# A change to a kernel

A Trainium2 kernel in raw Bass. Each change is traced through the code before it is run; then its result is given, and at the end why.

## The inputs

From the reference program:

~~~python
kernel_name = 'mk_decoder_preln_d2_seqx_r4_165c09'
~~~

The reference program's inputs, by name, type and shape:

~~~text
x: float32 [16, 128, 256]
ctx_1024: float32 [16, 128, 256]
itok_Bx1xSx1_0_63: int32 [16, 1, 128, 1]
mask_BxSxS2_bf0: bool [16, 128, 128]
L0_attn_qk: float32 [256, 256]
L0_attn_ov: float32 [256, 256]
L0_xattn_Wq: float32 [256, 256]
L0_xattn_bq: float32 [256]
L0_xattn_Wk: float32 [256, 256]
L0_xattn_bk: float32 [256]
L0_xattn_Wv: float32 [256, 256]
L0_xattn_bv: float32 [256]
L0_ffn_w_router: float32 [256, 16]
L0_ffn_b_router: float32 [16]
L0_ffn_w1: float32 [1024, 256]
L0_ffn_b1: float32 [1024]
L0_ffn_w2: float32 [256, 1024]
L0_ffn_b2: float32 [256]
L1_attn_w_qkv: float32 [768, 256]
L1_attn_b_qkv: float32 [768]
L1_attn_w_o: float32 [256, 256]
L1_attn_b_o: float32 [256]
L1_xattn_ln_q_w: float32 [256]
L1_xattn_ln_q_b: float32 [256]
L1_xattn_w_q: float32 [256, 256]
L1_xattn_b_q: float32 [256]
L1_xattn_ln_k_w: float32 [256]
L1_xattn_ln_k_b: float32 [256]
L1_xattn_w_k: float32 [256, 256]
L1_xattn_b_k: float32 [256]
L1_xattn_ln_v_w: float32 [256]
L1_xattn_ln_v_b: float32 [256]
L1_xattn_w_v: float32 [256, 256]
L1_xattn_b_v: float32 [256]
L1_xattn_ln_o_w: float32 [256]
L1_xattn_ln_o_b: float32 [256]
L1_xattn_w_o: float32 [256, 256]
L1_xattn_b_o: float32 [256]
L1_ffn_gate_weight: float32 [8, 256]
L1_ffn_w_gate: float32 [8, 128, 256]
L1_ffn_w_up: float32 [8, 128, 256]
L1_ffn_w_down: float32 [8, 256, 128]
L1_ffn_ws_gate: float32 [256, 256]
L1_ffn_ws_up: float32 [256, 256]
L1_ffn_ws_down: float32 [256, 256]
~~~

## The kernel

This version passes the check below. Parts that the changes do not touch are left out, as marked.

~~~python
from contextlib import ExitStack
import numpy as np
import concourse.bass as bass
from concourse import mybir
P = 128
F32 = mybir.dt.float32
BF16 = mybir.dt.bfloat16
F16 = mybir.dt.float16
U8 = mybir.dt.uint8
I32 = mybir.dt.int32
ALU = mybir.AluOpType
ACT = mybir.ActivationFunctionType
AX = mybir.AxisListType
B, S, D = 16, 128, 256
C = D // P
H, DH = 16, 16
PAIRS = B // 2
T = 2 * S
NB, BLOCK, TOPB = 16, 64, 4
FF = NB * BLOCK // P
E, EI, SHI = 8, 128, 256
SH = SHI // P
TOPE = 2
ROUTE_SCALE = 2.5
EPS = 1e-5
SLOTS = TOPE * B * S
TILES = SLOTS // P + E - 1
# ... lines 28 to 34 stand in the diff
                  ("gv", C), ("go", C), ("even", 1), ("odd", 1), ("place", B), ("lane", 1)):
    VEC[_name] = (sum(n for _, n in VEC.values()), _n)
NVEC = sum(n for _, n in VEC.values())
# ... lines 38 to 43 left out
def program(nc, x, ctxT, ctx, tokq, tokk, mask, ident, causal, expand, vec, rows, lnb, before, blank,
# ... lines 45 to 47 left out
    with stack:
# ... lines 49 to 52 left out
        X = sb("X", [P, B, D])
        idn = sb("idn", [P, P])
# ... lines 55 to 64 left out
        mb0 = sb("mb0", [P, B, S], BF16)
        mb1 = sb("mb1", [P, B, S], BF16)
# ... lines 67 to 76 left out
        Wx = sb("Wx", [P, 4, C, D])
        Wg = sb("Wg", [P, C, E])
        Wdown = sb("Wdown", [P, E * D])
        Wsg, Wsu, Wsd = sb("Wsg", [P, C, SHI]), sb("Wsu", [P, C, SHI]), sb("Wsd", [P, SH, D])
# ... lines 81 to 86 left out
        two = range(2)
# ... lines 88 to 96 left out
        bank = {n: stack.enter_context(nc.psum_tensor(n, [P, 512], F32)) for n in names}
        filled = {n: sem(f"filled_{n}") for n in names}
        drained = {n: sem(f"drained_{n}") for n in names}
# ... lines 100 to 110 left out
        pr0 = [sb(f"pr0{r}", [P, 2, S]) for r in two]
        pT0 = [sb(f"pT0{r}", [P, 2, S]) for r in two]
# ... lines 113 to 146 left out
        sgt = [pT0[1][:, r, :] for r in two]
# ... lines 148 to 151 left out
        routed = [t.rearrange("p (k d) -> p k d", k=2) for t in flat]
# ... lines 153 to 156 left out
        ls = sb("ls", [P, 2, E + 8 - TOPE])
        tops5 = sb("tops5", [P, 2, 8])
        kept5 = sb("kept5", [P, 2, E + 8 - TOPE])
        top = sb("top", [P, 2, 8])
        tops = sb("tops", [P, 2, 8])
        kept = sb("kept", [P, 2, NB + 8 - TOPB])
# ... lines 163 to 169 stand in the diff
        eg, eg1 = sb("eg", [P, 2, E]), sb("eg1", [P, 2, E])
        best = sb("best", [P, B, 8])
        den, dene, deni = sb("den", [P, B]), sb("dene", [P, B]), sb("deni", [P, B])
        share, comb = sb("share", [P, B, TOPE]), sb("comb", [P, B, TOPE])
# ... lines 174 to 179 left out
        slot_of = sb("slot_of", [P, PAIRS, 2, TOPE], I32)
# ... lines 181 to 191 left out
        def sems(names):
            return [sem(n) for n in names.split()]
        s_x0, s_x1, s_const, s_mask, s_out = sems("s_x0 s_x1 s_const s_mask s_out")
        s_ct, s_cx = sems("s_ct0 s_ct1"), sems("s_cx0 s_cx1")
        s_w = [sem(f"s_w{f}") for f in range(6)]
        s_small, s_zero, s_ones, s_bf, s_eq, s_mb, s_folded = sems("s_small s_zero s_ones s_bf s_eq s_mb s_folded")
        st_done, mv_done, ve_done, rstd_done, xn_done = sems("st_done mv_done ve_done rstd_done xn_done")
        xadd, xmid, heads_added = sems("xadd xmid heads_added")
        mx0_done, nmx0_done, sm0_done, ri0_done = sems("mx0_done nmx0_done sm0_done ri0_done")
        mx_done, ri_done, kM_done = sems("mx_done ri_done kM_done")
        cst_done, cmv_done, cve_done, crs_done = sems("cst_done cmv_done cve_done crs_done")
        rc_done, rk_done, rq_done = sems("rc_done rk_done rq_done")
        hst_done, hmv_done, hve_done, hrs_done = sems("hst_done hmv_done hve_done hrs_done")
        lmx_done, lsh_done, le_done, top_done, tops_done, kept_done, nm_done = sems(
            "lmx_done lsh_done le_done top_done tops_done kept_done nm_done")
        st5_done, mv5_done, ve5_done, rstd5_done, xn5_done, eg1_done, ls_done = sems(
            "st5_done mv5_done ve5_done rstd5_done xn5_done eg1_done ls_done")
        top5_done, tops5_done, kept5_done, picked_done, counted_done = sems(
            "top5_done tops5_done kept5_done picked_done counted_done")
        spots_done, first_done, one_done, slot_done = sems("spots_done first_done one_done slot_done")
        den_done, dene_done, deni_done, share_done, comb_done = sems(
# ... lines 213 to 219 stand in the diff
        s_yt = [sem(f"s_yt{r}") for r in range(4)]
        s_routed = [sem(f"s_routed{b}") for b in range(B)]
        sg_done = sem("sg_done")
# ... lines 223 to 229 stand in the diff
        def whole(W):
            return 0 <= W < 5 * PAIRS
# ... lines 232 to 242 left out
        spot = {}
        def begin(ring, *what):
            k, names = turns[ring], RINGS[ring]
            turns[ring] = k + 1
            spot[what] = names[k % len(names)], k // len(names) + 1
            return spot[what]
        def full(*what):
            b, n = spot[what]
            return filled[b], n
        def emptied(*what):
            b, n = spot[what]
            return drained[b], n
# ... lines 255 to 269 left out
        def _(pe):
            mm, tr = nc.tensor.matmul, nc.tensor.transpose
# ... lines 272 to 335 left out
            def scores(U, j):
# ... lines 337 to 349 left out
                for c in range(C):
                    for b, strip in sides:
                        last = mm(bank[b][:, c * T:(c + 1) * T], qT[U % 2][strip, c, j * S:(j + 1) * S],
                                  kM[U % 2][strip, c, j, :, :], start=masks is None, stop=True,
                                  skip_group_check=True)
# ... lines 355 to 470 left out
            def query4(W):
                b, n = begin("pj", "q", W)
                pe.wait_ge(drained[b], n - 1)
                pe.wait_ge(*emptied("xT", W))
# ... lines 475 to 489 left out
            def output4(U):
                b, n = begin("pj", "o", U)
                pe.wait_ge(drained[b], n - 1)
                pe.wait_ge(*emptied("hT", U))
                along_tokens(b, hdT[U % 2], Wx[:, 3])
            def turn5(p):
                b, n = begin("pj", "xT5", p)
                pe.wait_ge(drained[b], n - 1)
                pe.wait_ge(xn5_done, p + 1)
                turn_pair(b, xn[p % 4])
            def gate(p):
                b, n = begin("pj", "g", p)
                pe.wait_ge(drained[b], n - 1)
                pe.wait_ge(*emptied("xT5", p))
                along_tokens(b, kept_xT[p], Wg, E)
            def rank(p):
                b, n = begin("pj", "rank", p)
                pe.wait_ge(drained[b], n - 1)
                pe.wait_ge(picked_done, p + 1)
                pe.wait_ge(counted_done, 2 * p + 1)
                chosen = picked[p % 2]
                mm(bank[b][:, 0:2 * E], strict[:], chosen[:].rearrange("p j e -> p (j e)"), start=True, stop=False,
                   skip_group_check=True)
                mm(bank[b][:, 0:2 * E], ones[:], over(counted[:, p, :], 2), start=False, stop=False,
                   skip_group_check=True)
                mm(bank[b][:, E:2 * E], ones[:], chosen[:, 0, :], start=False, stop=True,
                   skip_group_check=True).then_inc(filled[b], 1)
            def totals():
                b, n = begin("pj", "totals")
                pe.wait_ge(drained[b], n - 1)
                pe.wait_ge(counted_done, 2 * PAIRS + 1)
                mm(bank[b][:, 0:E], ones[:], counted[:, PAIRS, :], start=True, stop=True).then_inc(filled[b], 1)
            def shared_up(p, e):
                b, n = begin("sc", "e", p, e)
                pe.wait_ge(drained[b], n - 1)
                if e == 0:
                    pe.wait_ge(*emptied("xT5", p))
                for i, w in enumerate((Wsg, Wsu)):
                    for c in range(C):
# ... lines 529 to 541 stand in the diff
                pe.wait_ge(drained[b], n - 1)
                pe.wait_ge(s_xt[t % 6], 16 * (t // 6 + 1))
                for c in range(C):
                    last = tr(bank[b][:, c * P:(c + 1) * P], xt[t % 6][:, c * P:(c + 1) * P], idn[:])
                last.then_inc(filled[b], 1)
            def expert_up(t, at):
                b, n = begin("sc", "gu", t)
                pe.wait_ge(drained[b], n - 1)
                pe.wait_ge(*emptied("xt", t))
                for c in range(C):
                    last = mm(bank[b][:, 0:2 * EI], xtT[t % 3][:, c * P:(c + 1) * P], Wgu[:, c, bass.ds(at, 2 * EI)],
                              start=c == 0, stop=c == C - 1)
                last.then_inc(filled[b], 1)
            def turn_hidden(t):
                b, n = begin("pj", "ht", t)
                pe.wait_ge(drained[b], n - 1)
                pe.wait_ge(*emptied("gu", t))
                tr(bank[b][:, 0:P], ht[t % 3], idn[:]).then_inc(filled[b], 1)
            def expert_down(t, at):
                b, n = begin("ov", "y", t)
                pe.wait_ge(drained[b], n - 1)
                pe.wait_ge(*emptied("ht", t))
                mm(bank[b][:, 0:D], htT[t % 3], Wdown[:, bass.ds(at, D)], start=True, stop=True).then_inc(filled[b], 1)
            def half(U, j):
# ... lines 566 to 577 left out
                (part0, part2)[j](U)
# ... lines 579 to 582 left out
            def dense(U, m):
                if stage(U) == 2:
                    if stage(U - 1) == 2:
                        down2(U - 1, m)
# ... lines 587 to 593 stand in the diff
                    query0(U + 1)
                elif f == 1:
# ... lines 596 to 602 left out
                if late(U, 35) is not None:
                    gate(late(U, 35))
                if late(U, 36) is not None:
                    rank(late(U, 36))
# ... lines 607 to 636 left out
            def part2(U):
                f = stage(U + 1)
                if f == 1:
                    value1(U + 1)
                elif f == 3:
                    value3(U + 1)
                elif f == 4:
# ... lines 644 to 651 stand in the diff
                    center(2)
            def part3(U):
# ... lines 654 to 669 left out
                if late(U, 34) is not None:
                    turn5(late(U, 34))
                if U == FOLD:
                    fold(3)
                if U == FOLD + 2:
                    center(3)
                if attends(U):
                    turn_probs(U, 7)
            pe.wait_ge(s_const, 48)
            for U in range(-3, UNITS + 2):
                if U == -1:
                    pe.wait_ge(s_w[0], 32)
                if U == PAIRS - 1:
                    pe.wait_ge(s_w[1], 64)
                if U == PAIRS:
# ... lines 685 to 693 left out
                if U == 4 * PAIRS - 2:
                    for i in range(4):
                        pe.wait_ge(*emptied("center", i))
                    pe.wait_ge(s_mb, 2)
                if U == 4 * PAIRS + 2:
# ... lines 699 to 704 stand in the diff
            for t in range(-2, TILES + 2):
                if 0 <= t < TILES:
# ... lines 707 to 710 left out
                    turn_tile(t + 2)
                if 0 <= t - 2:
# ... lines 713 to 726 stand in the diff
            def stats(src, b, s_b, n):
                for j in two:
# ... lines 729 to 735 left out
            def normalise(dst, src, m, s, done):
                for j in two:
                    last = v.tensor_scalar(dst[:, j, :], src(j), m[:, j, 0:1], s[:, j:j + 1],
                                           ALU.subtract, ALU.mult)
                last.then_inc(done, 1)
            def x_stats(W):
# ... lines 742 to 746 left out
                else:
                    dve.wait_ge(*emptied({1: "o0", 3: "y2", 4: "o", 5: "o"}[f], W - PAIRS))
                stats(lambda j: xs(p, j), bst[W % 2], st_done, W)
                averages(mv[W % 2], bst[W % 2], mv_done)
            def x_norm(W):
                p = W % PAIRS
                dve.wait_ge(rstd_done, W + 1)
                normalise(xn[W % 4], lambda j: xs(p, j), mv[W % 2], rstd[W % 2], xn_done)
            def softmax0(U):
# ... lines 756 to 758 left out
                v.tensor_tensor(sh[r][:], bank[b][:, 0:T].rearrange("p (j s) -> p j s", j=2),
                                over(caus[:], 2), ALU.add).then_inc(drained[b], 1)
                dve.wait_ge(drained[b], n)
                v.tensor_reduce(mx0[r][:], sh[r][:], AX.X, ALU.max).then_inc(mx0_done, 1)
                dve.wait_ge(mx0_done, U + 1)
                v.tensor_scalar(nmx[r][:], mx0[r][:], -1.0 / 16.0, None, ALU.mult).then_inc(nmx0_done, 1)
# ... lines 765 to 775 left out
            def maxima(U, n):
                b, k = spot["s", U, n]
                dve.wait_ge(filled[b], k)
                v.tensor_reduce(mx[n % 4][:], four(b), AX.X, ALU.max, negate=True).then_inc(mx_done, 1)
# ... lines 780 to 891 left out
            def norm5(p):
                dve.wait_ge(rstd5_done, p + 1)
                if p >= 4:
                    dve.wait_ge(s_scatter[p % 4], 64)
                v.tensor_copy(xw[p % 4][:, :, D + 1:WIDE], vecs[:, VEC["place"][0] + 2 * p:VEC["place"][0] + 2 * p + 2]
                              .unsqueeze(2))
                normalise(xn[p % 4], lambda j: xs(p, j), mv5[p % 2], rstd5[p % 2], xn5_done)
            def choose(p):
                dve.wait_ge(*emptied("g", p))
                v.tensor_scalar(eg1[:], eg[:], 3.0e38, 1.0, ALU.min, ALU.add).then_inc(eg1_done, 1)
                dve.wait_ge(eg1_done, p + 1)
                v.reciprocal(ls[:, :, 0:E], eg1[:]).then_inc(ls_done, 1)
                dve.wait_ge(ls_done, p + 1)
                for j in two:
                    last = v.max(best[:, 2 * p + j, :], ls[:, j, :])
                last.then_inc(top5_done, 1)
                dve.wait_ge(top5_done, p + 1)
                v.tensor_copy(tops5[:, :, 0:TOPE], best[:, 2 * p:2 * p + 2, 0:TOPE]).then_inc(tops5_done, 1)
                dve.wait_ge(tops5_done, p + 1)
                for j in two:
                    last = v.match_replace(kept5[:, j, :], tops5[:, j, :], ls[:, j, :], -2.0)
                last.then_inc(kept5_done, 1)
                dve.wait_ge(kept5_done, p + 1)
                dve.wait_ge(counted_done, max(2 * p - 1, 0))
                v.tensor_scalar(picked[p % 2][:], kept5[:, :, 0:E], -1.5, None, ALU.is_lt).then_inc(picked_done, 1)
            def settle(p):
                b, n = spot["rank", p]
                dve.wait_ge(filled[b], n)
                v.tensor_tensor(spots[:], bank[b][:, 0:2 * E].rearrange("p (j e) -> p j e", j=2), picked[p % 2][:],
                                ALU.mult).then_inc(drained[b], 1)
                dve.wait_ge(drained[b], n)
                for j in two:
                    last = v.scalar_tensor_tensor(first[:, j, :], ls[:, j, 0:E], best[:, 2 * p + j, 0:1], spots[:, j, :],
                                                  ALU.is_equal, ALU.mult)
                last.then_inc(first_done, 1)
                v.tensor_reduce(both[:], spots[:], AX.X, ALU.add).then_inc(one_done, 1)
                dve.wait_ge(first_done, p + 1)
                v.tensor_reduce(one[:], first[:], AX.X, ALU.max).then_inc(one_done, 1)
                dve.wait_ge(one_done, 2 * p + 2)
                v.tensor_tensor(slot_of[:, p, :, 1], both[:], one[:], ALU.subtract).then_inc(slot_done, 1)
                v.tensor_copy(slot_of[:, p, :, 0], one[:]).then_inc(slot_done, 1)
                v.tensor_copy(xw[p % 4][:, :, D:D + 1], one[:].unsqueeze(2)).then_inc(slot_done, 1)
            def table():
                b, n = spot["totals",]
                dve.wait_ge(filled[b], n)
                v.tensor_tensor(cnt[:], bank[b][:, 0:E], R("region"), ALU.subtract).then_inc(drained[b], 1)
                dve.wait_ge(drained[b], n)
                v.tensor_tensor(over_step, along(cnt[:], REGION // P), over(R("steps"), E), ALU.is_gt).then_inc(step_done, 1)
                dve.wait_ge(step_done, 1)
                v.tensor_reduce(many[:], over_step, AX.X, ALU.add).then_inc(many_done, 1)
                dve.wait_ge(many_done, 1)
                v.tensor_tensor(over_upto, over(many[:], E), R("upto").rearrange("p (a e) -> p a e", a=E),
                                ALU.mult).then_inc(upto_done, 1)
                dve.wait_ge(upto_done, 1)
                v.tensor_reduce(reach[:], over_upto, AX.X, ALU.add).then_inc(reach_done, 1)
                dve.wait_ge(reach_done, 1)
                v.tensor_tensor(behind, over(reach[:, 0:E - 1], TILES), along(R("tile"), E - 1),
                                ALU.is_le).then_inc(behind_done, 1)
                dve.wait_ge(behind_done, 1)
                v.tensor_reduce(who, behind, AX.X, ALU.add).then_inc(who_done, 1)
                v.tensor_tensor(tiles_behind, behind, over(many[:, 0:E - 1], TILES), ALU.mult).then_inc(behind_done, 1)
                dve.wait_ge(who_done, 1)
                v.tensor_scalar(who_at, who, float(D), None, ALU.mult).then_inc(tab_done, 1)
                v.scalar_tensor_tensor(base, who, float(REGION), R("tile128"), ALU.mult, ALU.add).then_inc(base_done, 1)
                dve.wait_ge(behind_done, 2)
                v.tensor_reduce(gone, tiles_behind, AX.X, ALU.add).then_inc(base_done, 1)
                dve.wait_ge(base_done, 2)
                v.scalar_tensor_tensor(row, gone, -float(P), base, ALU.mult, ALU.add).then_inc(row_done, 1)
                dve.wait_ge(row_done, 1)
                v.tensor_copy(row_at, row).then_inc(tab_done, 1)
                v.tensor_scalar(lane_row, row, V("lane"), None, ALU.add).then_inc(tab_done, 1)
            def shares():
                v.tensor_tensor(den[:], best[:, :, 0], best[:, :, 1], ALU.add).then_inc(den_done, 1)
                dve.wait_ge(den_done, 1)
                v.tensor_scalar(dene[:], den[:], 1e-20, None, ALU.add).then_inc(dene_done, 1)
# ... lines 967 to 969 left out
                v.tensor_tensor(share[:], best[:, :, 0:TOPE], along(deni[:], TOPE), ALU.mult).then_inc(share_done, 1)
                dve.wait_ge(share_done, 1)
                v.tensor_scalar(comb[:], share[:], ROUTE_SCALE, None, ALU.mult).then_inc(comb_done, 1)
            def shared_gated(p, e):
# ... lines 974 to 985 stand in the diff
                dve.wait_ge(sgt_done, t + 1)
                v.tensor_tensor(ht[t % 3], sgt[t % 2], bank[b][:, EI:2 * EI], ALU.mult).then_inc(drained[b], 1)
            def hidden_turned(t):
                b, n = spot["ht", t]
                dve.wait_ge(filled[b], n)
                v.tensor_copy(htT[t % 3], bank[b][:, 0:P]).then_inc(drained[b], 1)
            def tile_out(t):
                b, n = spot["y", t]
# ... lines 994 to 997 left out
            def targets(t):
                dve.wait_ge(s_xt[t % 6], 16 * (t // 6 + 1))
                v.scalar_tensor_tensor(ids[:, t:t + 1], xt[t % 6][:, D:D + 1], lane_row[:, t:t + 1],
                                       xt[t % 6][:, D + 1:WIDE], ALU.not_equal, ALU.add).then_inc(ids_done, 1)
            def routed_added(p, b, k):
                if k == 0:
                    dve.wait_ge(s_routed[b], 16)
                else:
                    dve.wait_ge(half_added[p], b % 2 + 1)
                v.scalar_tensor_tensor(X[:, b, :], routed[b][:, k, :], comb[:, b, k:k + 1], X[:, b, :], ALU.mult,
                                       ALU.add).then_inc((half_added, added)[k][p], 1)
            def half(U, j):
# ... lines 1010 to 1018 left out
                (part0, part2)[j](U)
                if f in ATT:
                    copy_probs(U, 4 * j)
                dense(U, 2 * j + 1)
                (part1, part3)[j](U)
# ... lines 1024 to 1030 stand in the diff
                if stage(U + 1) == 2:
                    router_logits(U + 1)
                if stage(U + 1) == 4:
                    biased(U + 1, 0)
                if late(U, 36) is not None:
                    settle(late(U, 36))
# ... lines 1037 to 1040 left out
            def part1(U):
# ... lines 1042 to 1048 left out
                    copy_probs(U, 2)
                if stage(U - 1) == 4:
# ... lines 1051 to 1056 stand in the diff
                    unfolded(1)
                if U == FOLD + 2:
                    centered(1)
                if attends(U):
                    copy_probs(U, 3)
            def part2(U):
                if stage(U + 1) in (1, 3):
                    values(U + 1)
                if stage(U + 1) == 2:
# ... lines 1066 to 1073 stand in the diff
                    centered(2)
            def part3(U):
                if stage(U + 2) == 4:
# ... lines 1077 to 1087 left out
                if U == FOLD + 2:
                    centered(3)
# ... lines 1090 to 1096 stand in the diff
                if stage(U) == 2:
                    ctx_stats(U % PAIRS)
            def alone1(U):
# ... lines 1100 to 1103 left out
                if U == -1:
                    dve.wait_ge(s_const, 48)
                    for i in two:
                        o = VEC[f"bq{i}"][0]
                        v.tensor_scalar(bq[i][:], vecs[:, o:o + C], (0.25, 0.0625)[i], None, ALU.mult)
                    v.tensor_copy(idnb[:], idn[:]).then_inc(s_bf, 1)
                if U == 2:
                    dve.wait_ge(s_mask, 48)
                    v.tensor_scalar(mb0[:], mask8, NEG, None, ALU.mult).then_inc(s_mb, 1)
                if U == 3:
                    v.tensor_tensor(mb1[:], tk, along(tq[:], S), ALU.not_equal).then_inc(s_eq, 1)
                if U == 4:
                    dve.wait_ge(s_eq, 1)
                    v.scalar_tensor_tensor(mb1[:], mb1[:], NEG, over(caus[:], B), ALU.mult, ALU.add).then_inc(s_mb, 1)
# ... lines 1118 to 1121 left out
                    dve.wait_ge(s_w[2], 64)
                    v.tensor_copy(expb[:], expd).then_inc(s_bf, 1)
# ... lines 1124 to 1129 stand in the diff
                    hidden_gated(t)
                if 0 <= t - 2:
# ... lines 1132 to 1135 left out
                    targets(t)
            def pair_added(p):
# ... lines 1138 to 1155 stand in the diff
            def copy_out(dst, *what, scale=1.0):
                b, n = spot[what]
# ... lines 1158 to 1162 left out
            def exps0(U):
                r = U % 2
                act.wait_ge(nmx0_done, U + 1)
                for j in two:
                    last = a(pr0[r][:, j, :], sh[r][:, j, :], ACT.Exp, bias=nmx[r][:, j:j + 1], scale=1.0 / 16.0,
                             accum_out=rsum[r][:, j:j + 1])
                last.then_inc(sm0_done, 1)
            def exps(U, n):
                b, k = spot["s", U, n]
                act.wait_ge(mx_done, 8 * att(U) + n + 1)
                for i in range(4):
                    last = a(pr[n % 4][:, i, :], bank[b][:, i * S:(i + 1) * S], ACT.Exp, bias=mx[n % 4][:, i:i + 1])
# ... lines 1175 to 1185 left out
            def hidden2(U, c):
                b, n = spot["h", U, c]
                act.wait_ge(filled[b], n)
                a(hT[U % 2][:, c, :], bank[b][:, 0:T], ACT.Relu, bias=V("b1", c)).then_inc(drained[b], 1)
# ... lines 1190 to 1192 left out
            def turned5(p):
                if p == 4:
                    act.wait_ge(s_init, 2 * 15 * 16)
                copy_out(kept_xT[p], "xT5", p)
            def gates(p):
                b, n = spot["g", p]
                act.wait_ge(filled[b], n)
                act.wait_ge(eg1_done, p)
                a(eg[:], bank[b][:, 0:2 * E].rearrange("p (j e) -> p j e", j=2), ACT.Exp,
                  scale=-1.0).then_inc(drained[b], 1)
            def shared_silu(p, e):
                b, n = spot["e", p, e]
                i = SH * p + e
                act.wait_ge(filled[b], n)
                if i >= 2:
                    act.wait_ge(*emptied("e", p - 1, e))
                a(sg[i % 2], bank[b][:, 0:T], ACT.Silu).then_inc(sg_done, 1)
            def hidden_silu(t):
                b, n = spot["gu", t]
                act.wait_ge(filled[b], n)
                if t >= 2:
                    act.wait_ge(*emptied("gu", t - 2))
                a(sgt[t % 2], bank[b][:, 0:EI], ACT.Silu).then_inc(sgt_done, 1)
            def half(U, j):
# ... lines 1217 to 1219 left out
                    exps(U, 4 * j)
                elif f == 0 and j == 0:
# ... lines 1222 to 1231 stand in the diff
                dense(U, 2 * j + 1)
                (part1, part3)[j](U)
            def dense(U, m):
# ... lines 1235 to 1239 left out
                elif stage(U) == 5 and m < SH:
                    shared_silu(U - 5 * PAIRS, m)
# ... lines 1242 to 1244 left out
            def part0(U):
# ... lines 1246 to 1250 left out
                if late(U, 35) is not None:
                    gates(late(U, 35))
# ... lines 1253 to 1268 left out
            def part2(U):
                if stage(U + 1) == 4:
                    copy_out(qT[(U + 1) % 2][:], "qT", U + 1, scale=0.25)
                if stage(U - 1) in (3, 4):
                    copy_out(hdT[(U - 1) % 2], "hT", U - 1)
            def part3(U):
# ... lines 1275 to 1283 left out
                if late(U, 34) is not None:
                    turned5(late(U, 34))
                if attends(U):
                    copy_probs(U, 7)
            for U in range(-3, UNITS):
                if U == PAIRS - 1:
                    act.wait_ge(s_bf, 1)
                if U == 2 * PAIRS:
# ... lines 1292 to 1297 stand in the diff
                if t + 2 < TILES:
                    copy_out(xtT[(t + 2) % 3], "xt", t + 2)
            for p in range(AHEAD, PAIRS):
                for e in range(SH):
                    shared_silu(p, e)
        @block.gpsimd
        def _(pool):
# ... lines 1305 to 1312 left out
            def inverse(m, e, dst, s_in, s_mid, s_out_, n, slope=None):
                pool.wait_ge(s_in, n + 1)
                var = m[:, :, 1:2].rearrange("p j o -> p (j o)")
                if slope is None:
                    g.tensor_scalar(e[:], var, EPS, None, ALU.add).then_inc(s_mid, 1)
                else:
                    g.tensor_scalar(e[:], var, slope, EPS * EPS, ALU.mult, ALU.add).then_inc(s_mid, 1)
                pool.wait_ge(s_mid, n + 1)
                g.tensor_tensor(dst[:], e[:], mhalf[:, 0:2], ALU.pow).then_inc(s_out_, 1)
# ... lines 1322 to 1324 left out
            def masked_keys(W, name, *what):
                pool.wait_ge(*emptied(*what))
# ... lines 1327 to 1332 left out
            def rotate(W, i):
                p = W % PAIRS
                pool.wait_ge(*emptied("qk"[i], W))
                src, side, dst, turned = (by_head(t[:, i]) for t in (rt, rc, rs, ro))
                g.tensor_tensor(side, src, over(R(("cosq", "cosk")[i]), 2 * H), ALU.mult).then_inc(rc_done, 1)
                sine = over(R(("sinq", "sink")[i]), 2 * H)
                hh = DH // 2
                g.tensor_tensor(dst[:, :, 0:hh], src[:, :, hh:DH], sine[:, :, 0:hh], ALU.mult).then_inc(rc_done, 1)
                g.tensor_tensor(dst[:, :, hh:DH], src[:, :, 0:hh], sine[:, :, hh:DH], ALU.mult).then_inc(rc_done, 1)
                pool.wait_ge(rc_done, 6 * p + 3 * (1 - i) + 3)
                g.tensor_tensor(turned, side, dst, ALU.add).then_inc((rq_done, rk_done)[i], 1)
            def x_plus(W):
# ... lines 1345 to 1350 left out
                if f == 3:
                    g.tensor_tensor(xp(p), xp(p), xn[W % 4], ALU.add).then_inc(xmid, 1)
                    pool.wait_ge(xmid, p + 1)
                row = {2: R("b2"), 3: R("bo1"), 4: bias4[:, 3, :]}[f]
                g.tensor_tensor(xp(p), xp(p), over(row, 2), ALU.add).then_inc(xadd, 1)
            def add_heads(U):
                p = U % PAIRS
                for j in two:
                    pool.wait_ge(*emptied("OT", U, j))
                g.tensor_tensor(xp(p), xp(p), hd[U % 2][:], ALU.add).then_inc(heads_added, 1)
            def count(p):
                pool.wait_ge(counted_done, 2 * p + 1)
                pool.wait_ge(picked_done, p + 1)
                g.tensor_tensor(picked_sum[:], picked[p % 2][:, 0, :], picked[p % 2][:, 1, :],
                                ALU.add).then_inc(counted_done, 1)
                pool.wait_ge(counted_done, 2 * p + 2)
                g.tensor_tensor(counted[:, p + 1, :], counted[:, p, :], picked_sum[:], ALU.add).then_inc(counted_done, 1)
            def scatter(p):
                if p == 0:
                    pool.wait_ge(s_init, 2 * 15 * 16)
                pool.wait_ge(slot_done, 3 * p + 3)
                for j in two:
                    for k in range(TOPE):
                        g.indirect_dma_start(sorted_x, bass.IndirectOffsetOnAxis(slot_of[:, p, j, k:k + 1], 0),
                                             xw[p % 4][:, j, :], None).then_inc(s_scatter[p % 4], 16)
# ... lines 1376 to 1382 left out
            def part0(U):
# ... lines 1384 to 1404 left out
            def part2(U):
                if stage(U + 1) == 4:
                    masked_keys(U + 1, None, "kT", U + 1)
                if stage(U - 1) == 4:
                    inverse(hmv[(U - 1) % 2], hve, hrs[(U - 1) % 2], hmv_done, hve_done, hrs_done, (U - 1) % PAIRS)
                if late(U, 36) is not None:
                    count(late(U, 36))
                    scatter(late(U, 36))
                if stage(U - 1) == 1:
                    add_heads(U - 1)
                if U == FOLD:
                    scale_weights(1)
# ... lines 1417 to 1421 left out
            def scale_weights(i):
                b, n = spot["fold", i]
                pool.wait_ge(filled[b], n)
                for c in range(C):
                    last = g.tensor_scalar(Wx[:, i, c, :], Wx[:, i, c, :], V(("gq", "gk", "gv", "go")[i], c), None,
                                           ALU.mult)
                last.then_inc(s_folded, 1)
            for U in range(-3, UNITS):
# ... lines 1430 to 1441 left out
                if U == PAIRS - 1:
                    pool.wait_ge(s_w[1], 64)
# ... lines 1444 to 1465 stand in the diff
                n = BINS // P // 15
                dst = sorted_x[i * n * P:(i + 1) * n * P, :].rearrange("(t p) w -> p t w", p=P)
                if i == 0:
                    sp.wait_ge(s_blank, 16)
                    sp.wait_ge(s_zero, 3)
                sp.dma_start(dst[:, :, 0:D], nothing.unsqueeze(1).to_broadcast([P, n, D])).then_inc(s_init, 16)
                sp.dma_start(dst[:, :, D:WIDE], blanks[:, i * n:(i + 1) * n, :]).then_inc(s_init, 16)
            sp.dma_start(X[:, 0:2, :], x[:, 0:2, :]).then_inc(s_x0, 16)
            for dst, src in ((idn, ident), (caus, causal), (vecs, vec)):
                sp.dma_start(dst[:], src).then_inc(s_const, 16)
            for dst, src in ((Wqk, w_qk), (Wov, w_ov)):
                sp.dma_start(dst[:], src).then_inc(s_w[0], 16)
            sp.dma_start(X[:, 2:B, :], x[:, 2:B, :]).then_inc(s_x1, 16)
            for dst, src in ((mask4[:], mask), (tq[:], tokq), (tk, tokk)):
                sp.dma_start(dst, src).then_inc(s_mask, 16)
            for r in two:
                sp.dma_start(cT[r][:], ctxT[:, :, r * T:(r + 1) * T]).then_inc(s_ct[r], 16)
            for dst, src in ((rws, rows), (Wq0, w_q0), (Wk0, w_k0), (Wv0, w_v0)):
                sp.dma_start(dst[:], src).then_inc(s_w[1], 16)
            for dst, src in ((Wr0[:], w_r0), (W1[:], w_1), (W2[:], w_2), (expd, expand)):
                sp.dma_start(dst, src).then_inc(s_w[2], 16)
            for dst, src in ((Wx, w_x), (lnbs, lnb)):
                sp.dma_start(dst[:], src).then_inc(s_w[4], 16)
            for dst, src in ((Wqkv, w_qkv), (Wo1, w_o1)):
                sp.dma_start(dst[:], src).then_inc(s_w[3], 16)
            sp.dma_start(blanks, blank).then_inc(s_blank, 16)
            for dst, src in ((Wg, w_g), (strict, before), (Wdown, w_down), (Wsg, ws_gate), (Wsu, ws_up), (Wsd, ws_down)):
                sp.dma_start(dst[:], src).then_inc(s_w[5], 16)
            for p in range(2, PAIRS):
                sp.wait_ge(*full("v", PAIRS + p - 2))
                sp.dma_start(cT[p % 2][:], ctxT[:, :, p * T:(p + 1) * T]).then_inc(s_ct[p % 2], 16)
                blank_rows(p - 2)
            for p in range(PAIRS):
                if p < 2:
                    sp.wait_ge(*full("v", 2 * PAIRS + p - 2))
                else:
                    sp.wait_ge(cst_done, p - 1)
                sp.dma_start(cx[p % 2][:], ctx[:, 2 * p:2 * p + 2, :]).then_inc(s_cx[p % 2], 16)
                blank_rows(PAIRS - 2 + p)
            blank_rows(2 * PAIRS - 2)
            for p in range(PAIRS):
                if p < 2:
                    sp.wait_ge(cst_done, PAIRS - 1 + p)
                else:
                    sp.wait_ge(*full("v", 4 * PAIRS + p - 2))
                if p == 2:
                    sp.wait_ge(*full("y2", 3 * PAIRS - 1))
                    sp.dma_start(W12[:], w_gu).then_inc(s_wgu, 16)
                sp.dma_start(cT[p % 2][:], ctxT[:, :, p * T:(p + 1) * T]).then_inc(s_ct[p % 2], 16)
            for r in range(4):
                sp.wait_ge(s_scatter[r], 2 * 4 * 16)
            sp.wait_ge(tab_done, 3)
            for t in range(TILES):
                if t >= 6:
                    sp.wait_ge(*emptied("xt", t - 6))
                    sp.wait_ge(ids_done, t - 5)
                at = sp.value_load(row_at[0:1, t:t + 1], min_val=0, max_val=BINS - P)
                sp.dma_start(xt[t % 6], sorted_x[bass.ds(at, P), :]).then_inc(s_xt[t % 6], 16)
            for r in range(4):
                sp.wait_ge(s_yt[r], 16 * ((TILES - r + 3) // 4))
# ... lines 1526 to 1533 stand in the diff
    import concourse.bacc as bacc
    from concourse.bass_utils import run_bass_kernel_spmd
# ... lines 1536 to 1540 left out
    def cols(a):
        return a.reshape(-1, P).T
# ... lines 1543 to 1546 left out
    at = np.arange(S, dtype=np.float32)
# ... lines 1548 to 1550 left out
    aq, ak = angles(at - S // 2), angles(at)
# ... lines 1552 to 1589 left out
        before=np.triu(np.ones((P, P), one), 1), blank=blank,
# ... lines 1591 to 1610 left out
~~~

## The check

Each version is built for the chip and then run in the instruction-level simulator with its race detector on. The run must end, and the outputs must be finite and agree with the reference within bounds. A version can fail by a data race, a semaphore race, a deadlock, NaN or inf, wrong values, a read of memory that it has not written, or a refusal by the build. The simulator fills memory that was never written with NaN and refuses most reads of bytes that still belong to an earlier tile. The race detector takes semaphore waits and drains, with what follows from them, as order. Queue order serves between TensorE's matmuls and transposes, except in the row-tile case below; on another engine it does not order a compute instruction's write after an earlier compute instruction's read, whatever the distance. It also counts as data races, when nothing orders them, two engines on one PSUM bank and 32-partition quadrant, reads included; two matmuls from different row tiles of one tiling mode into one bank and quadrant; and two Pool instructions in which different Q7 cores both read or both write the same 16 partitions, the cores being counted from each operand's start partition. A wait on an engine's compute instruction covers its earlier compute instructions. Most reads of SBUF or PSUM bytes last written under another tensor's name are refused, padding included.

## Change 1, to the kernel above

~~~diff
--- before.py
+++ after.py
@@ -28,7 +28,7 @@
 REGION = B * S
 BINS = (E - 1) * REGION + (TILES - REGION // P) * P
 WIDE = D + 2
-AHEAD = 6
+AHEAD = 5
 NEG = -1.0e30
 VEC = {}
 for _name, _n in (("bq0", C), ("bk0", C), ("b1", FF), ("bq1", C), ("bk1", C), ("gq", C), ("gk", C),
@@ -163,7 +163,9 @@
         nm = sb("nm", [P, 2, P])
         nmT = [mask4[:].rearrange("p b s -> p (b s)").bitcast(BF16)[:, r * T:(r + 1) * T] for r in two]
         sg = [t[:].rearrange("p j s -> p (j s)") for t in sh]
-        hm = [t[:].rearrange("p j s -> p (j s)") for t in (pr0[0], pr0[1], pT0[0])]
+        hm = [t[:].rearrange("p b s -> p (b s)").bitcast(F32)[:, r * T:(r + 1) * T] for t in (mb0, mb1) for r in range(4)]
+        diag = Wx[:].rearrange("p i c d -> p (i c d)")
+        diag = [diag[:, i * P:(i + 1) * P] for i in range(2 * TOPE * (PAIRS - AHEAD))]
         bst5 = sb("bst5", [P, 2, 6])
         mv5 = [sb(f"mv5{r}", [P, 2, 2]) for r in two]
         ve5, rstd5 = sb("ve5", [P, 2]), [sb(f"rstd5{r}", [P, 2]) for r in two]
@@ -213,7 +215,7 @@
             "den_done dene_done deni_done share_done comb_done")
         cnt_done, step_done, many_done, upto_done, reach_done, behind_done, who_done, base_done, row_done, tab_done = sems(
             "cnt_done step_done many_done upto_done reach_done behind_done who_done base_done row_done tab_done")
-        s_wgu, s_blank, s_init, ids_done, sgt_done = sems("s_wgu s_blank s_init ids_done sgt_done")
+        s_wgu, s_blank, s_init, ids_done, sgt_done, diag_done = sems("s_wgu s_blank s_init ids_done sgt_done diag_done")
         half_added, added = ([sem(f"{n}{p}") for p in range(PAIRS)] for n in ("half_added", "added"))
         s_scatter = [sem(f"s_scatter{r}") for r in range(4)]
         s_xt = [sem(f"s_xt{r}") for r in range(6)]
@@ -223,7 +225,7 @@
         ACT_TURNS = {1: (3, 7), 3: (3, 7), 4: (1, 3, 5, 7)}
         FOLD = 2 * PAIRS + 2
         block = stack.enter_context(nc.Block())
-        UNITS = 5 * PAIRS + AHEAD
+        UNITS = 5 * PAIRS + 1
         ATT = {1: 0, 3: 1, 4: 2}
         def stage(U):
             return U // PAIRS if 0 <= U < UNITS else None
@@ -529,13 +531,24 @@
                         last = mm(bank[b][:, i * T:(i + 1) * T], w[:, c, e * P:(e + 1) * P], kept_xT[p][:, c, :],
                                   start=c == 0, stop=c == C - 1)
                 last.then_inc(filled[b], 1)
-            def shared_down(p, e):
-                b, n = begin(("pj", "ov")[e], "d", p, e)
-                pe.wait_ge(drained[b], n - 1)
-                pe.wait_ge(*emptied("e", p, e))
-                for j in two:
-                    last = mm(bank[b][:, j * D:(j + 1) * D], hm[(SH * p + e) % 3][:, j * S:(j + 1) * S], Wsd[:, e, :],
-                              start=True, stop=True)
+            def shared_down(p):
+                b, n = begin("ov" if p < AHEAD else "pj", "d", p)
+                pe.wait_ge(drained[b], n - 1)
+                for j in two:
+                    for e in range(SH):
+                        pe.wait_ge(*emptied("e", p, e))
+                        last = mm(bank[b][:, j * D:(j + 1) * D], hm[(SH * p + e) % 8][:, j * S:(j + 1) * S], Wsd[:, e, :],
+                                  start=e == 0, stop=p < AHEAD and e == SH - 1, skip_group_check=True)
+                if p < AHEAD:
+                    last.then_inc(filled[b], 1)
+            def routed_sum(p):
+                b, n = spot["d", p]
+                pe.wait_ge(diag_done, 2 * TOPE * (p - AHEAD + 1))
+                for j in two:
+                    pe.wait_ge(s_routed[2 * p + j], 16)
+                    for k in range(TOPE):
+                        last = mm(bank[b][:, j * D:(j + 1) * D], diag[2 * TOPE * (p - AHEAD) + TOPE * j + k],
+                                  routed[2 * p + j][:, k, :], start=False, stop=k == TOPE - 1, skip_group_check=True)
                 last.then_inc(filled[b], 1)
             def turn_tile(t):
                 b, n = begin("pj", "xt", t)
@@ -587,7 +600,8 @@
                     up2(U, 2 * m)
                     up2(U, 2 * m + 1)
                 elif stage(U) == 5:
-                    (shared_up, shared_down)[m // 2](U - 5 * PAIRS, m % 2)
+                    if m < SH:
+                        shared_up(U - 5 * PAIRS, m)
             def part0(U):
                 f = stage(U + 1)
                 if f == 0:
@@ -644,8 +658,6 @@
                     turn_q(U + 1)
                 if stage(U - 1) in (3, 4):
                     turn_heads(U - 1)
-                if U == 43:
-                    totals()
                 if U == FOLD:
                     fold(2)
                 if U == FOLD + 2:
@@ -699,6 +711,26 @@
                     pe.wait_ge(s_w[5], 6 * 16)
                 for j in two:
                     half(U, j)
+            shared_up(1, 0)
+            gate(6)
+            rank(5)
+            shared_up(1, 1)
+            shared_down(0)
+            turn5(7)
+            rank(6)
+            shared_up(2, 0)
+            gate(7)
+            shared_up(2, 1)
+            shared_down(1)
+            rank(7)
+            shared_up(3, 0)
+            totals()
+            shared_up(3, 1)
+            shared_down(2)
+            shared_up(4, 0)
+            shared_up(4, 1)
+            shared_down(3)
+            shared_down(4)
             pe.wait_ge(tab_done, 3)
             pe.wait_ge(s_wgu, 16)
             at = {}
@@ -713,14 +745,17 @@
                     expert_down(t - 2, at[t - 2])
                 if 0 <= t - 1 < TILES:
                     turn_hidden(t - 1)
+            shared_up(5, 0)
+            shared_up(5, 1)
+            shared_up(6, 0)
+            shared_down(5)
+            shared_up(6, 1)
+            shared_up(7, 0)
+            shared_down(6)
+            shared_up(7, 1)
+            shared_down(7)
             for p in range(AHEAD, PAIRS):
-                shared_up(p, 0)
-                if p > AHEAD:
-                    shared_down(p - 1, 0)
-                    shared_down(p - 1, 1)
-                shared_up(p, 1)
-            shared_down(PAIRS - 1, 0)
-            shared_down(PAIRS - 1, 1)
+                routed_sum(p)
         @block.vector
         def _(dve):
             v = nc.vector
@@ -974,12 +1009,10 @@
                 b, n = spot["e", p, e]
                 i = SH * p + e
                 dve.wait_ge(sg_done, i + 1)
-                v.tensor_tensor(hm[i % 3], sg[i % 2], bank[b][:, T:2 * T], ALU.mult).then_inc(drained[b], 1)
-            def shared_added(p, e):
-                b, n = spot["d", p, e]
+                v.tensor_tensor(hm[i % 8], sg[i % 2], bank[b][:, T:2 * T], ALU.mult).then_inc(drained[b], 1)
+            def shared_added(p):
+                b, n = spot["d", p]
                 dve.wait_ge(filled[b], n)
-                if e:
-                    dve.wait_ge(*emptied("d", p, e - 1))
                 v.tensor_tensor(xp(p), twice(b), xp(p), ALU.add).then_inc(drained[b], 1)
             def hidden_gated(t):
                 b, n = spot["gu", t]
@@ -1024,7 +1057,8 @@
                 (alone0, alone1)[j](U)
             def dense(U, m):
                 if stage(U) == 5:
-                    (shared_gated, shared_added)[m // 2](U - 5 * PAIRS, m % 2)
+                    if m < SH:
+                        shared_gated(U - 5 * PAIRS, m)
             def part0(U):
                 if stage(U - 1) == 2 and stage(U) != 2:
                     residual("y2", U - 1)
@@ -1051,6 +1085,8 @@
                     head_stats(U - 1, 1)
                 if stage(U - 1) == 0:
                     inverse_sums0(U - 1)
+                if stage(U) == 0:
+                    x_norm(U + 2)
                 if stage(U - 2) == 0:
                     residual0(U - 2)
                 if U == FOLD:
@@ -1066,8 +1102,6 @@
                     router_choice(U + 1)
                 if late(U, 35) is not None:
                     choose(late(U, 35))
-                if U == 43:
-                    table()
                 if U == FOLD:
                     unfolded(2)
                 if U == FOLD + 2:
@@ -1090,7 +1124,7 @@
                 if attends(U):
                     copy_probs(U, 7)
             def alone0(U):
-                if stage(U + 2) in (0, 1, 2, 3):
+                if stage(U + 2) in (0, 1, 2, 3) and stage(U) != 0:
                     x_norm(U + 2)
                 if late(U, 34) is not None:
                     norm5(late(U, 34))
@@ -1124,6 +1158,26 @@
             for U in range(-3, UNITS):
                 for j in two:
                     half(U, j)
+            shared_gated(1, 0)
+            norm5(7)
+            settle(5)
+            choose(6)
+            shared_gated(1, 1)
+            shared_added(0)
+            settle(6)
+            shared_gated(2, 0)
+            choose(7)
+            shared_gated(2, 1)
+            shared_added(1)
+            settle(7)
+            shared_gated(3, 0)
+            table()
+            shared_gated(3, 1)
+            shared_added(2)
+            shared_gated(4, 0)
+            shared_gated(4, 1)
+            shared_added(3)
+            shared_added(4)
             shares()
             for t in range(TILES + 2):
                 if t < TILES:
@@ -1138,18 +1192,19 @@
                 for k in two:
                     for j in two:
                         routed_added(p, 2 * p + j, k)
+            shared_gated(5, 0)
+            shared_gated(5, 1)
+            shared_gated(6, 0)
+            pair_added(0)
+            shared_gated(6, 1)
+            pair_added(1)
+            shared_gated(7, 0)
+            pair_added(2)
+            shared_gated(7, 1)
+            pair_added(3)
+            pair_added(4)
             for p in range(AHEAD, PAIRS):
-                shared_gated(p, 0)
-                if p > AHEAD:
-                    shared_added(p - 1, 0)
-                    shared_added(p - 1, 1)
-                shared_gated(p, 1)
-            for p in (1, 3):
-                pair_added(p)
-            shared_added(PAIRS - 1, 0)
-            shared_added(PAIRS - 1, 1)
-            for p in (4, 5, 6, 7):
-                pair_added(p)
+                shared_added(p)
         @block.scalar
         def _(act):
             a = nc.scalar.activation
@@ -1222,10 +1277,13 @@
                     exps0(U)
                 if attends(Z):
                     copy_out(oT[k][:], "O", Z, k)
+                if j == 1 and f in (3, 4):
+                    part2(U)
                 if f in ATT:
                     exps(U, 4 * j + 1)
                 dense(U, 2 * j)
-                (part0, part2)[j](U)
+                if not (j == 1 and f in (3, 4)):
+                    (part0, part2)[j](U)
                 if f in ATT:
                     exps(U, 4 * j + 2)
                     copy_probs(U, 4 * j)
@@ -1292,6 +1350,16 @@
                     act.wait_ge(s_bf, 2)
                 for j in two:
                     half(U, j)
+            shared_silu(1, 0)
+            gates(6)
+            shared_silu(1, 1)
+            turned5(7)
+            shared_silu(2, 0)
+            gates(7)
+            shared_silu(2, 1)
+            for p in range(3, AHEAD):
+                for e in range(SH):
+                    shared_silu(p, e)
             for t in range(-2, TILES):
                 if 0 <= t:
                     hidden_silu(t)
@@ -1444,22 +1512,16 @@
                     g.tensor_scalar(counted[:, 0, :], R("region"), 1.0 / P, None, ALU.mult).then_inc(counted_done, 1)
                 for m in range(4):
                     slot(U, m)
+            inverse(mv5[1], ve5, rstd5[1], mv5_done, ve5_done, rstd5_done, 7)
+            for p in (5, 6, 7):
+                count(p)
+                scatter(p)
+            pool.wait_ge(comb_done, 1)
             for t in range(TILES):
                 tile_scatter(t)
-            pool.wait_ge(comb_done, 1)
-            for p in (0, 2):
-                pool.wait_ge(*emptied("d", p, 1))
-                for b in (2 * p, 2 * p + 1):
-                    pool.wait_ge(s_routed[b], 16)
-                    for k in two:
-                        last = g.tensor_scalar(routed[b][:, k, :], routed[b][:, k, :], comb[:, b, k:k + 1], None, ALU.mult)
-                    last.then_inc(half_added[p], 1)
-                for b in (2 * p, 2 * p + 1):
-                    pool.wait_ge(half_added[p], b % 2 + 1)
-                    g.tensor_tensor(X[:, b, :], X[:, b, :], routed[b][:, 0, :], ALU.add).then_inc(half_added[p], 1)
-                for b in (2 * p, 2 * p + 1):
-                    pool.wait_ge(half_added[p], b % 2 + 3)
-                    g.tensor_tensor(X[:, b, :], X[:, b, :], routed[b][:, 1, :], ALU.add).then_inc(added[p], 1)
+                if t < len(diag):
+                    b, k = 2 * AHEAD + t // TOPE, t % TOPE
+                    g.tensor_scalar(diag[t], idn[:], comb[:, b, k:k + 1], None, ALU.mult).then_inc(diag_done, 1)
         @block.sync
         def _(sp):
             def blank_rows(i):
@@ -1526,8 +1588,11 @@
             for b in range(B):
                 rows_of = routed_y[b * P * TOPE:(b + 1) * P * TOPE, :].rearrange("(p k) d -> p (k d)", k=TOPE)
                 sp.dma_start(routed[b].rearrange("p k d -> p (k d)"), rows_of).then_inc(s_routed[b], 16)
-            for p in (1, 3, 0, 4, 5, 2, 6, 7):
-                sp.wait_ge(added[p], 2)
+            for p in range(PAIRS):
+                if p < AHEAD:
+                    sp.wait_ge(added[p], 2)
+                else:
+                    sp.wait_ge(*emptied("d", p))
                 sp.dma_start(out[:, 2 * p:2 * p + 2, :], X[:, 2 * p:2 * p + 2, :]).then_inc(s_out, 16)
             sp.wait_ge(s_out, 16 * PAIRS)
 def kernel(**inputs):
~~~

### Trace

1. The diff in order.
 - AHEAD 6 to 5.
 - `hm` becomes 8 F32 views over mb0/mb1; `diag` becomes 12 column blocks of Wx.
 - New semaphore `diag_done`; UNITS is 41.
 - PE: `shared_down(p)` handles both e in one bank, and `routed_sum(p)` is new. dense keeps only `shared_up`. totals moves. A tail is added before and after the tile loop.
 - DVE: `hm[i % 8]`, one `shared_added(p)`, `x_norm` moved to part1 in stage 0, a tail, pairs 5 to 7 finished by `shared_added`.
 - ACT: part2 earlier for f in (3,4), and a tail of gates/turned5/silu.
 - Pool: inverse, count and scatter for the late pairs. `comb_done` is waited before the tile scatters. diag is written, and the routed adds are removed.
 - SP: the output waits change.

2. Sizes. mb0 is 16*128 = 2048 bf16 = 1024 fp32 = 4*T, so r = 0..3 fits and both tensors give 8 views. `diag` needs 2*2*3 = 12 blocks, 1536 columns. Wx has 4*2*256 = 2048, and the highest block ends at 1536. Both views keep their own tensor's name.

3. Is hm overwritten while PE still reads it? i = 2p+e. `shared_gated(4, 0)` has i = 8 and writes hm[0], read by `shared_down(0)`. It waits `sg_done` 9, behind ACT's wait on filled of e(4,0), and PE issues that after `shared_down(0)`. Middle: (5,0) has i = 10, hm[2], with `shared_down(1)` earlier on PE. Last: (7,1) has i = 15, hm[7], with `shared_down(3)` earlier. For the first write, i = 0, the same chain passes filled of e(0,0), behind the stage 4 score matmuls that read the masks. This closes for PE readers.

4. diag: Pool writes after `pool.wait_ge(comb_done, 1)`. comb follows `settle(7)` and `table()`, which waited on PE fills later than all stage 4 projections from Wx. `routed_sum(5)` waits `diag_done` 4, (6) waits 8, (7) waits 12. Writes occur at t = 0..11, in order p, j, k: b = 10 + t//2, k = t%2, matching index 4(p-5)+2j+k. idn and comb are in SBUF, legal for Pool. Closed.

5. Do the late pairs deadlock? PE `rank(5)` needs `counted_done` 11, which count(4) reaches at U = 40, and picked 6 from choose(5). `rank(6)` needs 13 from count(5) and choose(6). choose(6) follows settle(5) and gates(6), whose gate(6) is already issued. scatter(5) needs `slot_done` 18 from settle(5). `rank(7)` needs 15, from count(6), behind scatter(5). totals needs 17, from count(7), behind scatter(6), which needs settle(6). Pool's inverse(…, 7) comes before all of these, so `norm5(7)` receives rstd5 8. No cycle appears.

6. Buffers of the router chain: `choose(7)` writes picked[1] after waiting `counted_done` 13, so count(5) has read it. rank(5) has been consumed through settle(5). ls is rewritten by choose(6) only after settle(5), and choose(6) first waits on its own later `eg1_done`, which covers settle's reads. Closed.

7. The "pj" ring for `d` of 5, 6, 7: these three stay open together until `routed_sum`. The ring's bank list is in lines left out, so whether it holds three banks is not visible, and no fault is charged. Drains per bank: each `d` has one fill and one `shared_added`, so counts agree. `emptied("d", p)` on SP follows the X write of `shared_added`.

8. The contents of the `d` bank, p < AHEAD. The loop is j outer, e inner, with `start=e == 0`. p = 0: j=0 e=0 start (columns 0-255), j=0 e=1 adds, j=1 e=0 start (columns 256-511), j=1 e=1 adds. The Trainium skill's PSUM page states that a start clears the bits, not the data, of the whole 2 KiB bank in the quadrants written. The third matmul clears the bits of columns 0-255, but nothing more is added there and the data stays. `shared_added` reads correct sums. Closed for p = 0..4.

9. The `d` bank, p = 5. After `shared_down(5)`: columns 0-255 hold the shared expert sum of batch 10 with bits clear, and columns 256-511 hold batch 11's sum with bits set. Does anything set the bits of 0-255 before more is added? Only `shared_down(6)`, `shared_down(7)` and `shared_up` run between, on other turns of the ring or, for `shared_up`, on the "sc" ring. The next matmul on this bank is `routed_sum(5)`, j=0 k=0: `mm(bank[b][:, 0:D], diag[0], routed[10][:, 0, :], start=False, stop=False)`. Bits are clear, so it overwrites. It sets the bits, and k=1 then adds. The bank ends with comb0*routed0 + comb1*routed1, and the shared expert term of batch 10 is gone. For j=1 the bits are set by e=1's predecessor, so k=0 adds and batch 11 is right.

10. Could the check of groups stop this earlier? `skip_group_check=True` is given on all of them, so that check raises nothing. The same order holds for p = 6 and 7, so batches 12 and 14 lose their shared term as well. The passing `rank` differs: its only start covers all 2*E columns and the later matmuls carry start=False.

11. `shared_added(5)` then adds the bank to X, and SP writes it out. The values are finite. An entire shared expert contribution is missing on three of sixteen batches, well beyond rounding.

12. The moved `x_norm` keeps its `rstd_done` wait and remains in half 0. ACT's earlier `part2(U)` in stages 3 and 4 waits on fills whose PE order against the scores is partly in lines left out, so nothing is decided there. In the tail, X for p >= AHEAD is written only by DVE; the removed Pool adds take their `half_added` counts with them, and `routed_added` for k=1 waits b%2+1 = 1 or 2, met by DVE's own two increments.

13. Weighing: the lost partial sum in step 9 happens on every schedule, with finite values and no error. Ring size and ACT order are only unseen possibilities. The forecast is a run that ends, with batches 10, 12 and 14 disagreeing with the reference.

Verdict before the run: it gives wrong values (chance of passing: 6 in 100).

### Result

The version deadlocked.

~~~text
DeadlockException: Deadlock detected!
simulate(): machine quiescent with 14 timeline(s) still parked — deadlock:
  Core 0: ACT waits for PE, PE waits for DVE, DVE waits for ACT.
  Core 0: ACT is stuck at I-11098 (EventSemaphore, just before kernel.py:1264): filled_sc2 (Sem105) is 66 and must be >= 67. PE I-5273 (Matmult, kernel.py:531) would add 1, but comes 17 instructions after I-5252, where PE is stuck; 13 more instructions would add to it.
  Core 0: PE is stuck at I-5252 (Matmult, kernel.py:278): xn5_done (Sem175) is 7 and must be >= 8. DVE I-8862 (TensorScalarPtr, kernel.py:773) would add 1, but comes 4 instructions after I-8857, where DVE is stuck.
  Core 0: DVE is stuck at I-8857 (TensorTensor, kernel.py:1012): sg_done (Sem254) is 2 and must be >= 3. ACT I-11099 (Activation, kernel.py:1264) would add 1, but comes 1 instruction after I-11098, where ACT is stuck; 13 more instructions would add to it.
  Core 0: SP is stuck at I-12408 (EventSemaphore, just before kernel.py:1584): s_scatter1 (Sem225) is 64 and must be >= 128. PL I-12
~~~

## Trying a fix

PE is stuck at `xn5_done` 7 of 8, which is `turn5(7)`; ACT (`filled_sc2` 66 of 67) and DVE (`sg_done` 2 of 3) stand at pair 1's first half, whose `shared_up(1, 0)` PE has not reached. The tail puts it before its own `turn5(7)`, so the stuck one is in the loop. With UNITS 41, PE's `range(-3, UNITS + 2)` still runs U = 41 and 42; likely `late(41, 34)` is 7. Thus gate, rank and turn5 are issued there and again in the tail, while the other engines stop at U = 40. The SP line is cut. A repair must issue each once; guarding the three late calls keeps any other work of those units. Step 9 found a second fault: the second start in `shared_down` clears the first half's bits, so its j=1 matmuls move behind the j=0 routed sum.

~~~diff
--- before.py
+++ after.py
@@ -535,5 +535,5 @@
                 b, n = begin("ov" if p < AHEAD else "pj", "d", p)
                 pe.wait_ge(drained[b], n - 1)
-                for j in two:
+                for j in range(2 if p < AHEAD else 1):
                     for e in range(SH):
                         pe.wait_ge(*emptied("e", p, e))
@@ -547,4 +547,8 @@
                 for j in two:
                     pe.wait_ge(s_routed[2 * p + j], 16)
+                    if j == 1:
+                        for e in range(SH):
+                            mm(bank[b][:, D:2 * D], hm[(SH * p + e) % 8][:, S:2 * S], Wsd[:, e, :],
+                               start=e == 0, stop=False, skip_group_check=True)
                     for k in range(TOPE):
                         last = mm(bank[b][:, j * D:(j + 1) * D], diag[2 * TOPE * (p - AHEAD) + TOPE * j + k],
@@ -615,7 +619,7 @@
                 elif f == 4:
                     query4(U + 1)
-                if late(U, 35) is not None:
+                if U < UNITS and late(U, 35) is not None:
                     gate(late(U, 35))
-                if late(U, 36) is not None:
+                if U < UNITS and late(U, 36) is not None:
                     rank(late(U, 36))
                 if U == FOLD:
@@ -680,5 +684,5 @@
                 if whole(U + 2):
                     turn_x(U + 2)
-                if late(U, 34) is not None:
+                if U < UNITS and late(U, 34) is not None:
                     turn5(late(U, 34))
                 if U == FOLD:
~~~

PE then leaves the loop after the same late work as DVE and ACT, and reaches `shared_up(1, 0)`, which frees ACT, DVE, `norm5(7)` and the tail's only `turn5(7)`. Each half of a late `d` bank now finishes its sum before another start clears bits; the six `hm` views read late are not rewritten. Left open are the depth of the "pj" ring, which must hold three banks, and what memory `routed` shares. A pass is somewhat more likely than not. Chance of passing: 62 in 100.

The patched version passed the check.

The run confirms that the version passes with both repairs together. It does not test the guard alone, so the need for the change to `shared_down` and `routed_sum` is unproven by a run, and nothing was run on a chip. The patch cures the fault: the duplicate calls are no longer issued. The value 7 for `late(41, 34)` was a guess at left-out lines; the message bears it out, since PE waits for `xn5_done` 8 ahead of the tail's first `shared_up`. Given up: the j = 1 shared matmuls of pairs 5 to 7 no longer precede the wait for `s_routed`. The loop's range is another place to mend, provided that the left-out lines need no other work from those two trips.

## Why change 1 failed

Each engine issues in program order, so a wait whose increment stands behind the waiting engine's own later work can never be met. Before the change the two extra trips of PE were harmless: UNITS was 46, past the last late work, and no tail repeated those calls. A chip would hang too; the Trainium skill's debugging page names unsatisfiable semaphore waits as a cause.

The trace in hindsight. Step 5 went wrong: "No cycle appears." It took PE's tail to begin after U = 40, as the other engines' tails do. Step 1 wrote "UNITS is 41" without setting it against the unchanged `range(-3, UNITS + 2)` on PE and `range(-3, UNITS)` on ACT and DVE. Running trip 41 gives `gate(6)`, `rank(5)` and `turn5(7)`, calls that the tail repeats. DVE's order, `shared_gated(1, 0)` before `norm5(7)`, was printed as well.

Step 9's lost shared term appears sound by the PSUM page, but no run tested it: the first stopped before it, and the patched version finishes each half's sum before another start. Step 13 made it the forecast although the hang comes earlier.

To carry over. When a change shortens a shared trip count and moves work into tails, write each engine's last trips from its own range expression and look for tail calls that an extra trip already issues.
